# A change to a kernel

A Trainium2 kernel in raw Bass. Each change is traced through the code before it is run; then its result is given, and at the end why.

## The inputs

From the reference program:

~~~python
kernel_name = 'mk_recurrent_d1_jaxref_r4_699e76'
~~~

The reference program's inputs, by name, type and shape:

~~~text
L0_attn_x: float32 [4, 512, 512]
L0_attn_wq: float32 [2048, 512]
L0_attn_wk: float32 [512, 512]
L0_attn_wv: float32 [512, 512]
L0_attn_wo: float32 [512, 2048]
L0_ffn_gate_w: float32 [512, 1536]
L0_ffn_up_w: float32 [512, 1536]
L0_ffn_down_w: float32 [1536, 512]
L0_ffn_gate_scale: float32 [1536]
L0_ffn_up_scale: float32 [1536]
L0_ffn_down_scale: float32 [512]
~~~

## The kernel

This version passes the check below. Parts that the changes do not touch are left out, as marked.

~~~python
from contextlib import ExitStack
import concourse.bass as bass
# ... lines 3 to 8 stand in the diff
P = 128
NB, S, D = 4, 512, 512
H, HKV, DH = 16, 4, 128
FF = 1536
EPS = 1e-5
KT = D // P
TT = S // P
MT = FF // P
NG = HKV
HG = H // HKV
PT = 1 + HG
ROT = DH // 2
HALF = S // 2
BLOCKS = [(2, 0, 2, 2, 2), (2, 2, 2, 2, 2), (3, 0, HG, 3, 1), (0, 0, HG, 1, 1), (1, 0, HG, 1, 1), (0, 0, HG, 0, 1)]
NBL = len(BLOCKS)
OTILES = [(slice(0, 2), slice(HALF, S)), (slice(2, 4), slice(HALF, S)),
# ... lines 25 to 39 left out
XRING = 6
ORDER = [1, 2, 3, 0]
LGROUPS = [(0, 2), (2, 4), (4, 8), (8, 12), (12, 16)]
# ... lines 43 to 49 left out
UNITS = [(s, m) for m in range(MT) for s in (0, 1)] + [(s, m) for s in (2, 3) for m in range(MT)]
NU = len(UNITS)
UNIT = {sm: u for u, sm in enumerate(UNITS)}
TRING = 3
QK = 1 + HG
VT_AT = {(2, m): 2 * TT + m for m in range(TT)} | {(3, m): 3 * TT + m for m in range(TT)}
NV = NB * TT
VSLOT = 2
VFIRST = 4
SPILL = 4
LND = 4
DECAY_JOBS = [(2, 0), (2, 1), (0, 0), (0, 1), (1, 0), (1, 1), (3, 0), (3, 1)]
REFETCH = {2: 0, 3: 1, 4: 0, 5: 1}
VD_AT = {}
for x, t in enumerate((1, 3, 5, 7, 9, 11, 13, 15)):
# ... lines 65 to 70 stand in the diff
def attention_mlp_kernel(nc, x_nat, x_t, attn_w, wv_tab, out_w, mlp_w, scales, rope_tab, decay_tab, q_decay_tab,
                         k_decay_tab, ident_in, out):
    ctx = ExitStack()
    with ctx:
        sem = lambda name: ctx.enter_context(nc.semaphore(name))
        def sb(name, shape, dt=F32, scope=ctx):
            return scope.enter_context(nc.sbuf_tensor(name, shape, dt))
        v_dram = nc.dram_tensor("v_split", (NB, NG, P, 2, TT, DH), F32, kind="Internal").ap()
        vd_dram = nc.dram_tensor("v_decayed", (NB, NG, P, VD, 2, S), F32, kind="Internal").ap()
        xn_dram = nc.dram_tensor("xn_split", (NB, P, 2, KT, S), F32, kind="Internal").ap()
        g_dram = nc.dram_tensor("mlp_gate", (KT, P, NB * S), F32, kind="Internal").ap()
# ... lines 82 to 84 left out
        tail_sb = sb("tail_sb", [P, 2, KT, S], scope=tail)
        tail.close()
        xn0 = sb("xn0", [P, 2, KT, S], F32R)
# ... lines 88 to 90 left out
        fz0 = sb("fz0", [P, 2, S], scope=early)
# ... lines 92 to 95 left out
        vd_split = sb("vd_split", [P, 2, 2, S], F32R, scope=middle)
        v_raw = sb("v_raw", [P, 2, NG, DH], scope=middle)
        vd_sb = sb("vd_sb", [P, 2, S], scope=middle)
# ... lines 99 to 101 left out
        rope = sb("rope", [P, 2, S])
        stage_all = sb("stage", [P, 2 * KT, KT * P])
        stage = stage_all[:, 2 * KT - XRING:, :]
        assert nc.sbuf_base >= early_end + XRING * KT * P * 4
        mlp = ExitStack()
        xn12 = sb("xn12", [P, 2, 2, KT, S], F32R, scope=mlp)
        gu_w = sb("gu_w", [P, MT, 2, KT, P], F32R, scope=mlp)
        wv = sb("wv", [P, 2, KT, NG * DH], F32R, scope=mlp)
        gu_end = nc.sbuf_base
        dn_w = sb("dn_w", [P, MT, KT, P], F32R, scope=mlp)
        f_all = sb("f_all", [P, MT, S], scope=mlp)
        fsplit = sb("fsplit", [P, FRING, 2, S], F32R, scope=mlp)
        gout = sb("gout", [P, KT, S], scope=mlp)
        scale_sb = sb("scale_sb", [P, 2 * MT + KT], scope=mlp)
        stats = sb("stats", [P, NB * TT, 6], scope=mlp)
        mv = sb("mv", [P, NB * TT, 2], scope=mlp)
# ... lines 118 to 120 left out
        rstd = sb("rstd", [P, NB * TT], scope=mlp)
        nmr = sb("nmr", [P, NB * TT], scope=mlp)
# ... lines 123 to 125 left out
        rot1 = sb("rot1", [P, RRING, S])
        rot2 = sb("rot2", [P, RRING, S])
        q_r = sb("q_r", [P, 2, HG, S], F32R)
        k_r = sb("k_r", [P, 2, S], F32R)
        kn_r = sb("kn_r", [P, 2, VD, DH], F32R)
        v_r = sb("v_r", [P, 2, TT, DH], F32R)
        vd_r = sb("vd_r", [P, VD, 2, S], F32R)
        d_sb = sb("d_sb", [P, SRING, S])
        d_r = sb("d_r", [P, SRING, 2, S], F32R)
# ... lines 135 to 139 left out
        o_r = sb("o_r", [P, 2, HG, S], F32R)
        acc = sb("acc", [P, NB, KT, S])
        fin = stage_all[:].rearrange("p (u t) s -> p u t s", t=2)
        bank = [ctx.enter_context(nc.psum_tensor(f"bank{i}", [P, 512], F32)) for i in range(8)]
        down_ps = bank[0:4]
        gu_ps = bank[4:7]
        sc_ps = bank[0:3]
        o_ps = [bank[3], bank[6], bank[7], bank[3]]
        inter_ps = o_ps[0:2]
        proj_ps = [bank[4], bank[5], bank[0], bank[1], bank[2]]
        out_ps = [bank[4], bank[6], bank[5], bank[4]]
        def st_bank(n):
            return bank[7] if is_first(n) else bank[3]
        tail_ps = [bank[5], bank[0], bank[4], bank[1], bank[2], bank[6]]
        TAIL = [(0, slice(HALF, S)), (1, slice(HALF, S)), (2, slice(0, S)), (3, slice(0, S)), (0, slice(0, HALF)), (1, slice(0, HALF))]
        def tail_in(u):
            return tail_sb[:, :, u, :]
        def proj_bank(n, tile):
            return ([bank[4], bank[5], bank[6], bank[4], bank[5]] if is_first(n) else proj_ps)[tile]
        kt_ps = bank[7]
        def v_bank(v):
            return bank[4 + v] if v < TT else bank[v - TT] if v < 2 * TT else bank[7]
        def v_slot(v):
            return v_first[v % VFIRST // 2][:, v % 2] if v < 2 * TT else vs[:, v % VSLOT]
        def v_ring(v):
            return (v % VFIRST, v // VFIRST) if v < 2 * TT else (VFIRST + v % VSLOT, (v - 2 * TT) // VSLOT)
        def xn_of(s):
            return xn12[:, s - 1] if s in (1, 2) else xn0[:]
        x_in = [sem(f"x_in{i}") for i in range(XRING)]
        w_first = [sem(f"w_first{i}") for i in range(SLABS * PARTS)]
        w_in = [sem(f"w_in{i}") for i in range(WRING)]
        const_in = sem("const_in"); ident_sem = sem("ident_sem"); rope_in = sem("rope_in")
        decay_in = sem("decay_in"); k_decay_in = sem("k_decay_in"); xn_in = sem("xn_in")
        aw_in = sem("aw_in"); ow_in = sem("ow_in"); gate_out = sem("gate_out"); xn_out = sem("xn_out"); xn_out0 = sem("xn_out0")
# ... lines 174 to 179 stand in the diff
        k_exp = sem("k_exp"); k_made = sem("k_made"); k_neg = sem("k_neg"); w_ready = sem("w_ready")
        gu_done = sem("gu_done"); silu_d = sem("silu_d"); f_d = sem("f_d"); f_hi = sem("f_hi"); f_lo = sem("f_lo")
        down_d = sem("down_d"); gate_d = sem("gate_d")
        aw_hi = sem("aw_hi"); aw_lo = sem("aw_lo"); ow_hi = sem("ow_hi"); ow_lo = sem("ow_lo")
        proj_d = sem("proj_d"); turned = sem("turned"); rot_d = sem("rot_d"); qk_sum = sem("qk_sum")
        qk_hi = sem("qk_hi"); qk_lo = sem("qk_lo")
        wv_in = [sem(f"wv_in{k}") for k in range(KT)]; wv_hi = sem("wv_hi"); wv_lo = sem("wv_lo")
        v_d = sem("v_d"); v_hi = sem("v_hi"); v_lo = sem("v_lo")
        v_out = [sem(f"v_out{i}") for i in range(VFIRST + VSLOT)]; v_back = [sem(f"v_back{i}") for i in range(VSLOT)]
        raw_d = sem("raw_d"); vd_m = sem("vd_m"); vd_hi = sem("vd_hi"); vd_lo = sem("vd_lo")
        vd_out = [sem("vd_out0"), sem("vd_out1")]
        v_in = sem("v_in"); vd_in = sem("vd_in"); state_d = sem("state_d")
        kt_d = sem("kt_d"); kn_hi = sem("kn_hi"); kn_lo = sem("kn_lo")
        score_d = sem("score_d"); decayed = sem("decayed"); q_decayed = sem("q_decayed")
        d_hi = sem("d_hi"); d_lo = sem("d_lo"); d_used = sem("d_used"); st_hi = sem("st_hi"); st_lo = sem("st_lo")
        o_hi = sem("o_hi"); o_lo = sem("o_lo"); out_d = sem("out_d"); acc_d = sem("acc_d")
        fin_p = sem("fin_p"); fin_d = sem("fin_d")
        tail_out = sem("tail_out"); tail_acc = sem("tail_acc"); tail_p = sem("tail_p"); tail_d = sem("tail_d")
        block = ctx.enter_context(nc.Block())
        def ln_ps(i):
            return bank[i % TT] if i < 2 * TT else bank[7]
# ... lines 201 to 219 left out
        def _(sp):
            def load_x(i):
                if i >= XRING:
                    sp.wait_ge(ln_t, i - XRING + 1)
                sp.dma_start(stage[:, i % XRING, :], x_nat[ORDER[i // TT], :, i % TT, :]).then_inc(x_in[i % XRING], 16)
# ... lines 225 to 231 left out
            def spill_xn(s):
                sp.wait_ge(ln_lo, TT * (s + 1))
                sp.dma_start(xn_dram[ORDER[s]], xn_of(s).bitcast(F32)).then_inc(xn_out0 if s == 0 else xn_out, 16)
            def spill_last(i):
                a, k = i // 2, i % 2 * 2
                sp.wait_ge(ln_lo, NB * TT)
                sp.dma_start(xn_dram[ORDER[NB - 1], :, a, k:k + 2, :], xn0[:, a, k:k + 2, :].bitcast(F32)).then_inc(xn_out, 16)
            def store_gates(s):
                for d in range(KT):
                    sp.wait_ge(gate_d, s * KT + d + 1)
                    sp.dma_start(g_dram[d, :, bass.ts(ORDER[s], S)], gout[:, d, :]).then_inc(gate_out, 16)
# ... lines 243 to 245 left out
            def load_aw(g):
                sp.dma_start(stage[:, 0:PT, :], attn_w[g]).then_inc(aw_in, 16)
# ... lines 248 to 262 left out
                for part in range(2):
                    sp.dma_start(vs[:, r, part], v_dram[ORDER[s], :, :, part, j, :].rearrange("g p e -> p g e")).then_inc(v_back[r], 16)
            def store_vd(x, half):
                s, j = DECAY_JOBS[x]
                for g in (2 * half, 2 * half + 1):
                    y = NG * x + g
                    sp.wait_ge(vd_lo, y + 1)
                    sp.dma_start(vd_dram[ORDER[s], g, :, j], vd_split[:, y % 2].bitcast(F32)).then_inc(vd_out[y % 2], 16)
            for i in range(TT):
                load_x(i)
# ... lines 273 to 283 stand in the diff
            store_v(0)
            load_w(2)
            for v in range(1, TT + 1):
                store_v(v)
            load_w(3)
            for v in range(TT + 1, 2 * TT):
                store_v(v)
            load_w(4)
            spill_xn(0)
            for i in range(2 * TT, 3 * TT):
                load_x(i)
# ... lines 295 to 298 left out
            for i in range(3 * TT, 4 * TT):
                load_x(i)
            spill_xn(2)
            for s in (2, 3):
                store_gates(s - 2)
                for m in range(MT):
# ... lines 305 to 312 left out
                    if (s, m) == (2, MT - SPILL):
                        sp.wait_ge(ln_t, NB * TT)
                        sp.dma_start(stage[:, 0:PT, :], attn_w[0]).then_inc(aw_in, 16)
# ... lines 316 to 319 left out
            sp.dma_start(stage[:, 0:HG, :], out_w[0]).then_inc(ow_in, 16)
# ... lines 321 to 326 left out
            sp.wait_ge(v_d, NV)
# ... lines 328 to 338 left out
            def load_fin(b, u):
                if b >= 1:
                    sp.wait_ge(stored[u], 16 * b)
                sp.dma_start(fin[:, u, 0, :], x_t[u, :, bass.ts(b, S)]).then_inc(fin_ld[u], 16)
                sp.dma_start(fin[:, u, 1, :], g_dram[u, :, bass.ts(b, S)]).then_inc(fin_ld[u], 16)
            def store_fin(b, u):
                sp.wait_ge(fin_d, b * KT + u + 1)
                sp.dma_start(out[u, :, bass.ts(b, S)], fin[:, u, 0, :]).then_inc(stored[u], 16)
            def group(g, final):
                for b in range(NB):
# ... lines 349 to 364 left out
                    if b == NB - 1 and not final:
                        sp.wait_ge(aw_lo, g * PT + 2 * PT)
                        sp.dma_start(stage[:, 0:HG, :], out_w[g + 1]).then_inc(ow_in, 16)
# ... lines 368 to 385 left out
            def load_tail(u):
                tokens = slice((NB - 1) * S, NB * S)
# ... lines 388 to 391 left out
            def last_stores():
                for k, (u, cols) in enumerate(TAIL):
# ... lines 394 to 396 left out
                    sp.dma_start(out[u, :, (NB - 1) * S + cols.start:(NB - 1) * S + cols.stop],
# ... lines 398 to 408 left out
        def _(act):
            def norm(i):
                act.wait_ge(rstd_d, i // TT + 2)
                act.activation(stage[:, i % XRING, :], stage[:, i % XRING, :], ACT.Identity,
                               bias=nmr[:, i:i + 1], scale=rstd[:, i:i + 1]).then_inc(normed, 1)
            def norm_hi(i):
                s, j = divmod(i, TT)
                act.wait_ge(ln_t, i + 1)
                if i == 3 * TT:
                    act.wait_ge(xn_out0, 16)
                act.copy(xn_of(s)[:, 0, :, bass.ts(j, P)],
                         ln_ps(i)[:].rearrange("p (k c) -> p k c", k=KT)).then_inc(ln_hi, 1)
            def w_floor(q):
                m, c0, c1 = PIECES[q]
                act.wait_ge(k_exp, q + 1)
                act.activation(mag[:, c0:c1], mag[:, c0:c1], ACT.Relu, bias=floor_b[:],
                               scale=F8_SCALE).then_inc(k_made, 1)
            def silu_gate(s, m):
                u = UNIT[s, m]
                act.wait_ge(gu_done, 2 * u + 1)
                if s == 0 and m >= 2:
                    act.wait_ge(f_lo, m - 1)
                elif s >= 2:
                    act.wait_ge(f_lo, (s - 1) * MT + m + 1)
                if s == 1 and m in (KT, KT + 2):
                    act.wait_ge(v_out[2 + (m - KT) // 2], 32 * (2 * TT // VFIRST))
                dst = fz0[:, m % 2, :] if s == 0 else f_all[:, m, :]
                act.activation(dst, gu_ps[(2 * u) % 3][:], ACT.Silu, scale=scale_sb[:, m:m + 1]).then_inc(silu_d, 1)
            def fuse_hi(e):
                s, m = divmod(e, MT)
                act.wait_ge(f_d, UNIT[s, m] + 1)
# ... lines 440 to 450 left out
            def aw_split_hi(g, t):
                act.wait_ge(aw_in, g * 16 + 16)
                act.copy(aw[:, 0, t, :, :], stage[:, t, :]).then_inc(aw_hi, 1)
            def wv_split_hi(k):
                act.wait_ge(wv_in[k], 16)
                act.copy(wv[:, 0, k, :], wv_raw[:, k, :]).then_inc(wv_hi, 1)
            def v_round(v):
                act.wait_ge(v_d, v + 1)
                r, use = v_ring(v)
                if use >= 1:
                    act.wait_ge(v_out[r], 32 * use)
                if v == 2 * TT:
                    act.wait_ge(w_ready, ready(MT - 1, down=True))
                elif v in (2 * TT + 2, 2 * TT + 3):
                    act.wait_ge(raw_d, v - 2 * TT - 1)
                elif v >= 3 * TT:
                    act.wait_ge(raw_d, v - 3 * TT + 5)
                act.copy(v_slot(v)[:, 0].bitcast(F32R), v_bank(v)[:].rearrange("p (g e) -> p g e", g=NG)).then_inc(v_hi, 1)
            def vd_round(x, half):
                for g in (2 * half, 2 * half + 1):
                    y = NG * x + g
                    act.wait_ge(vd_m, y + 1)
                    if y >= 2:
# ... lines 474 to 508 stand in the diff
                silu_gate(1, m)
                if m + 2 < MT:
                    w_floor(PARTS * SLABS + m + 2 - SLABS)
                if m in (6, 7):
                    norm(2 * TT + 2 * (m - 6))
                    norm(2 * TT + 2 * (m - 6) + 1)
                if 7 <= m < 7 + TT:
                    norm_hi(2 * TT + m - 7)
            fuse_hi(MT)
            for r in range(2):
                act.wait_ge(v_out[r], 32 * (2 * TT // VFIRST))
            for s in (2, 3):
                for m in range(MT):
# ... lines 522 to 524 left out
                    silu_gate(s, m)
                    if (s, m) in VD_AT:
                        vd_round(*VD_AT[s, m])
                    if (s, m) in VT_AT:
                        v_round(VT_AT[s, m])
                    if s == 2 and m in (2, 3):
                        norm(3 * TT + 2 * (m - 2))
                        norm(3 * TT + 2 * (m - 2) + 1)
                    if s == 2 and LND <= m < LND + TT:
                        norm_hi(3 * TT + m - LND)
# ... lines 535 to 541 left out
            def ow_split_hi(g, h):
# ... lines 543 to 545 left out
                act.copy(ow[:, 0, h, :], stage[:, h, :]).then_inc(ow_hi, 1)
# ... lines 547 to 606 left out
            def step(n, g, b, start=False, edge=False, final=False, last=False):
# ... lines 608 to 625 left out
                if edge:
                    beside = {r: [lambda t=t: aw_split_hi(g + 1, t) for t in ts] for r, ts in ((0, (3, 4)),)}
# ... lines 628 to 647 left out
        def _(dve):
            def tile_stats(i):
                dve.wait_ge(x_in[i % XRING], 16 * (i // XRING + 1))
                dve.bn_stats(stats[:, i, :], stage[:, i % XRING, :]).then_inc(stats_d, 1)
            def mean_var(grp):
                i0, i1 = LGROUPS[grp]
                dve.wait_ge(stats_d, i1)
                for i in range(i0, i1):
                    dve.bn_aggr(mv[:, i, :], stats[:, i, :]).then_inc(aggr_d, 1)
                dve.wait_ge(aggr_d, i1)
# ... lines 658 to 664 stand in the diff
                dve.wait_ge(newton, c + 1)
# ... lines 666 to 680 stand in the diff
                hi, lo = (xn_of(s)[:, part, :, bass.ts(j, P)] for part in range(2))
                dve.tensor_tensor(lo, ln_ps(i)[:].rearrange("p (k c) -> p k c", k=KT), hi.bitcast(F32),
                                  ALU.subtract).then_inc(ln_lo, 1)
            def w_exponent(q):
                m, c0, c1 = PIECES[q]
                if m < SLABS:
                    dve.wait_ge(w_first[q], 16)
                else:
                    dve.wait_ge(w_in[m % WRING], 16 * ((m - SLABS) // WRING + 1))
                if m >= SLABS:
                    dve.wait_ge(w_ready, ready(m - 1, down=True))
                elif m == 1:
                    dve.wait_ge(w_ready, ready(0, down=True) if c0 >= GU else c0 // (KT * P) + 1)
                dve.tensor_scalar(mag[:, c0:c1].bitcast(I32), wst[:, m % WRING, c0:c1].bitcast(I32),
                                  EXP_MASK, None, ALU.bitwise_and).then_inc(k_exp, 1)
            def w_round(q):
                m, c0, c1 = PIECES[q]
                dve.wait_ge(k_made, q + 1)
                dve.scalar_tensor_tensor(out=wst[:, m % WRING, c0:c1], in0=mag[:, c0:c1], scalar=F8_FLOOR,
                                         in1=wst[:, m % WRING, c0:c1], op0=ALU.add, op1=ALU.subtract).then_inc(k_neg, 1)
                dve.wait_ge(k_neg, q + 1)
                if c0 < GU:
                    top = min(c1, GU)
                    dve.scalar_tensor_tensor(out=gu_w[:, m].rearrange("p a k c -> p (a k c)")[:, c0:top],
                                             in0=mag[:, c0:top], scalar=F8_FLOOR, in1=wst[:, m % WRING, c0:top],
                                             op0=ALU.add, op1=ALU.subtract).then_inc(w_ready, 1)
                if c1 > GU:
                    dve.scalar_tensor_tensor(out=dn_w[:, m].rearrange("p k c -> p (k c)"), in0=mag[:, GU:c1], scalar=F8_FLOOR,
                                             in1=wst[:, m % WRING, GU:c1], op0=ALU.add, op1=ALU.subtract).then_inc(w_ready, 1)
            def fuse(s, m):
                u = UNIT[s, m]
                f = fz0[:, m % 2, :] if s == 0 else f_all[:, m, :]
                dve.wait_ge(gu_done, 2 * u + 2)
                dve.wait_ge(silu_d, u + 1)
                dve.scalar_tensor_tensor(out=f, in0=gu_ps[(2 * u + 1) % 3][:], scalar=scale_sb[:, MT + m:MT + m + 1],
                                         in1=f, op0=ALU.mult, op1=ALU.mult).then_inc(f_d, 1)
            def wv_split_lo(k):
                dve.wait_ge(wv_hi, k + 1)
                dve.tensor_tensor(wv[:, 1, k, :], wv_raw[:, k, :], wv[:, 0, k, :].bitcast(F32), ALU.subtract).then_inc(wv_lo, 1)
            def v_rest(v):
                dve.wait_ge(v_hi, v + 1)
                dve.tensor_tensor(v_slot(v)[:, 1].bitcast(F32R), v_bank(v)[:].rearrange("p (g e) -> p g e", g=NG),
                                  v_slot(v)[:, 0], ALU.subtract).then_inc(v_lo, 1)
            def vd_mult(x, half):
                s, j = DECAY_JOBS[x]
                if half == 0:
# ... lines 727 to 730 left out
                    dve.tensor_tensor(v_raw[:, x % 2], vs[:, x % VSLOT, 0], vs[:, x % VSLOT, 1], ALU.add).then_inc(raw_d, 1)
                dve.wait_ge(raw_d, x + 1)
                for g in (2 * half, 2 * half + 1):
# ... lines 734 to 736 left out
                    dve.tensor_tensor(vd_sb[:, g % 2, :].rearrange("p (h e) -> p h e", h=HG),
                                      v_raw[:, x % 2, g, :].unsqueeze(1).broadcast_to([P, HG, DH]),
                                      k_decay[:, g, j, :].unsqueeze(2).broadcast_to([P, HG, DH]), ALU.mult).then_inc(vd_m, 1)
            def vd_rest(x, half):
                for g in (2 * half, 2 * half + 1):
                    y = NG * x + g
                    dve.wait_ge(vd_hi, y + 1)
                    dve.tensor_tensor(vd_split[:, y % 2, 1, :], vd_sb[:, y % 2, :], vd_split[:, y % 2, 0, :].bitcast(F32),
                                      ALU.subtract).then_inc(vd_lo, 1)
            def aw_split_lo(g, t):
                dve.wait_ge(aw_hi, g * PT + t + 1)
# ... lines 748 to 802 stand in the diff
                    w_round(PARTS * SLABS + m + 1 - SLABS)
                fuse(0, m)
                if m + 2 < MT:
                    w_exponent(PARTS * SLABS + m + 2 - SLABS)
                if m in (4, 5):
                    tile_stats(2 * TT + 2 * (m - 4))
                    tile_stats(2 * TT + 2 * (m - 4) + 1)
                if m == 5:
                    mean_var(3)
                if m == 6:
                    inv_std(3)
                if 7 <= m < 7 + TT:
                    norm_lo(2 * TT + m - 7)
                fuse(1, m)
            dve.wait_ge(k_decay_in, 16)
            for s in (2, 3):
                for m in range(MT):
                    if s == 2 and m < 2:
                        tile_stats(3 * TT + 2 * m)
                        tile_stats(3 * TT + 2 * m + 1)
                    if s == 2 and m == 1:
                        mean_var(4)
                    if s == 2 and m == 2:
                        inv_std(4)
                    if (s, m) in VD_AT:
                        vd_mult(*VD_AT[s, m])
                    fuse(s, m)
                    if (s, m) in VD_AT:
                        vd_rest(*VD_AT[s, m])
                    if (s, m) in VT_AT:
                        v_rest(VT_AT[s, m])
                    if s == 2 and LND <= m < LND + TT:
                        norm_lo(3 * TT + m - LND)
                    if s == 3 and AW_FROM <= m < AW_FROM + PT:
                        aw_split_lo(0, m - AW_FROM)
            def ow_split_lo(g, h):
                dve.wait_ge(ow_hi, g * HG + h + 1)
                dve.tensor_tensor(ow[:, 1, h, :], stage[:, h, :], ow[:, 0, h, :].bitcast(F32),
                                  ALU.subtract).then_inc(ow_lo, 1)
            dve.wait_ge(rope_in, 16)
            def rotate(n, r):
# ... lines 844 to 854 left out
                dve.tensor_tensor(rot1[:, r % RRING, :], proj_bank(n, r)[:], rope[:, 0, :], ALU.mult)
                dve.tensor_tensor(rot2[:, r % RRING, :], rot2[:, r % RRING, :], rope[:, 1, :],
                                  ALU.mult).then_inc(rot_d, 1)
            def qk_rest(n, r):
                dve.wait_ge(qk_hi, n * QK + r + 1)
                dst, hi = (k_r[:, 1, :], k_r[:, 0, :]) if r == 0 else (q_r[:, 1, r - 1, :], q_r[:, 0, r - 1, :])
                dve.tensor_tensor(dst, rot1[:, r % RRING, :], hi.bitcast(F32), ALU.subtract).then_inc(qk_lo, 1)
            def q_decay_head(n, h):
# ... lines 863 to 865 left out
                dve.tensor_tensor(d_sb[:, slot(e), bass.ts(h % 2, HALF)], rot1[:, (h + 1) % RRING, HALF:S],
                                  q_decay[:, h, :], ALU.mult).then_inc(q_decayed, 1)
            def kn_rest(n):
                dve.wait_ge(kn_hi, n + 1)
                dve.tensor_tensor(kn_r[:, 1, :, :], kt_ps[:, 0:HALF].rearrange("p (t e) -> p t e", t=VD),
                                  kn_r[:, 0, :, :].bitcast(F32), ALU.subtract).then_inc(kn_lo, 1)
            def st_rest(n):
                dve.wait_ge(st_hi, n + 1)
                dve.tensor_tensor(st_r[:, 1, :, :], st_bank(n)[:].rearrange("p (h e) -> p h e", h=HG),
                                  st_r[:, 0, :, :].bitcast(F32), ALU.subtract).then_inc(st_lo, 1)
# ... lines 876 to 894 left out
            def decay_block(n, t):
                j, h0, nh, i0, ni = BLOCKS[t]
# ... lines 897 to 903 left out
                dve.tensor_tensor(by_head(d_sb[:, slot(e), :]), by_head(sc_ps[t % TRING][:]),
                                  decay[:, h0:h0 + nh, i0 - j:i0 - j + ni, :], ALU.mult).then_inc(decayed, 1)
            def o_rest(n, i):
                dve.wait_ge(o_hi, n * NOT + i + 1)
                hs, qs = OTILES[i]
                dve.tensor_tensor(o_r[:, 1, hs, qs], o_ps[i][:].rearrange("p (h c) -> p h c", h=hs.stop - hs.start),
                                  o_r[:, 0, hs, qs].bitcast(F32), ALU.subtract).then_inc(o_lo, 1)
            def accumulate(n, g, b, u):
                dve.wait_ge(out_d, n * KT + KT + u + 1)
                if is_first(g):
                    dve.tensor_copy(acc[:, b, u, :], out_ps[u][:]).then_inc(acc_d, 1)
                    return
                dve.tensor_tensor(acc[:, b, u, :], out_ps[u][:], acc[:, b, u, :], ALU.add).then_inc(acc_d, 1)
            def finish(n, b, u):
                dve.wait_ge(acc_d, n * KT + KT + u + 1)
                dve.wait_ge(fin_ld[u], b * 32 + 32)
                dve.tensor_tensor(fin[:, u, 1, :], acc[:, b, u, :], fin[:, u, 1, :], ALU.mult).then_inc(fin_p, 1)
                dve.wait_ge(fin_p, b * KT + u + 1)
                dve.tensor_tensor(fin[:, u, 0, :], fin[:, u, 1, :], fin[:, u, 0, :], ALU.add).then_inc(fin_d, 1)
            def tail_piece(k):
# ... lines 924 to 927 left out
                dve.tensor_tensor(acc[:, b, u, cols], tail_ps[k][:, 0:width], acc[:, b, u, cols],
                                  ALU.add).then_inc(tail_acc, 1)
                dve.wait_ge(tail_ld[u], 32)
                dve.wait_ge(tail_acc, k + 1)
                dve.tensor_tensor(gate, acc[:, b, u, cols], gate, ALU.mult).then_inc(tail_p, 1)
                dve.wait_ge(tail_p, k + 1)
                dve.tensor_tensor(x, gate, x, ALU.add).then_inc(tail_d, 1)
            def step(n, g, b, start=False, edge=False, final=False, last=False):
# ... lines 936 to 962 left out
                if edge:
                    beside = {r: [lambda t=t: aw_split_lo(g + 1, t) for t in ts] for r, ts in ((0, (3, 4)),)}
# ... lines 965 to 983 left out
        def _(pool):
            pool.memset(floor_b[:], -F8_FLOOR).then_inc(floor_c, 1)
            pool.memset(minus_half[:], -0.5).then_inc(pow_c, 1)
            pool.wait_ge(pow_c, 1)
            def power(grp):
                i0, i1 = LGROUPS[grp]
                pool.wait_ge(var_d, grp + 1)
                pool.tensor_tensor(rs[:, 1, i0:i1], rs[:, 0, i0:i1], minus_half[:, 0:i1 - i0], ALU.pow).then_inc(pow_d, 1)
            def fuse_rest(e):
# ... lines 993 to 995 left out
                pool.tensor_tensor(fsplit[:, e % FRING, 1, :], src, fsplit[:, e % FRING, 0, :].bitcast(F32),
                                   ALU.subtract).then_inc(f_lo, 1)
# ... lines 998 to 1010 left out
            def decayed_rest(n, e):
                pool.wait_ge(d_hi, n * NEL + e + 1)
                pool.tensor_tensor(d_r[:, slot(e), 1, :], d_sb[:, slot(e), :],
                                   d_r[:, slot(e), 0, :].bitcast(F32), ALU.subtract).then_inc(d_lo, 1)
            def projections(n, beside={}):
                for r in range(QK):
# ... lines 1017 to 1019 left out
                    pool.tensor_tensor(rot1[:, r % RRING, :], rot1[:, r % RRING, :], rot2[:, r % RRING, :],
                                       ALU.add).then_inc(qk_sum, 1)
# ... lines 1022 to 1025 left out
            def finish(n, b, u):
                pool.wait_ge(acc_d, n * KT + KT + u + 1)
                pool.wait_ge(fin_ld[u], b * 32 + 32)
                pool.tensor_tensor(fin[:, u, 1, :], acc[:, b, u, :], fin[:, u, 1, :], ALU.mult).then_inc(fin_p, 1)
                pool.wait_ge(fin_p, b * KT + u + 1)
                pool.tensor_tensor(fin[:, u, 0, :], fin[:, u, 1, :], fin[:, u, 0, :], ALU.add).then_inc(fin_d, 1)
# ... lines 1032 to 1044 left out
                            2: [lambda: fuse_rest(first + 4), lambda: fuse_rest(first + 5)],
                            3: [lambda: fuse_rest(first + 6), lambda: fuse_rest(first + 7)],
                            4: [lambda: fuse_rest(first + 8), lambda: fuse_rest(first + 9)],
                            QK: [lambda: fuse_rest(first + 10), lambda: fuse_rest(first + 11)]})
            for t in range(HEAD):
                decayed_rest(0, SC + t)
            run_steps(pool, step)
        @block.tensor
        def _(pe):
            def products(dst, pairs, start=True, stop=True):
                for x, (a, b) in enumerate(pairs):
# ... lines 1056 to 1078 stand in the diff
                elif v in (2 * TT, 3 * TT):
                    pe.wait_ge(ln_lo, v + TT)
                else:
                    pe.wait_ge(v_lo, v)
                v_part(v, range(len(SPLIT))).then_inc(v_d, 1)
            def ln_transpose(i):
                pe.wait_ge(normed, i + 1)
                if TT <= i < 2 * TT:
                    pe.wait_ge(ln_lo, i - TT + 1)
                elif i in (2 * TT, 3 * TT):
                    pe.wait_ge(v_lo, i)
                elif i > 2 * TT:
                    pe.wait_ge(ln_lo, i)
                for k in range(KT):
                    last = pe.transpose(ln_ps(i)[:, bass.ts(k, P)], stage[:, i % XRING, bass.ts(k, P)], ident[:])
# ... lines 1094 to 1099 left out
            def gate_up_half(u, side, part):
                s, m = UNITS[u]
                return products(gu_ps[(2 * u + side) % 3][:], [(gu_w[:, m, side, k, :], xn_of(s)[:, part, k, :]) for k in range(KT)],
                                start=(part == 0), stop=(part == 1))
            def gate_up(u):
                s, m = UNITS[u]
                for side in range(2):
                    if s == 0:
                        pe.wait_ge(w_ready, 2 * m + side + 1 if m < SLABS else ready(m))
                    elif m == 0:
                        pe.wait_ge(ln_lo, TT * (s + 1))
                    free_bank(2 * u + side)
                    for part in range(2):
                        last = gate_up_half(u, side, part)
                    last.then_inc(gu_done, 1)
            def down(e):
                s, m = divmod(e, MT)
                pe.wait_ge(f_lo, e + 1)
                if s == 0:
                    pe.wait_ge(w_ready, ready(m, down=True))
                if e == 0:
                    pe.wait_ge(v_lo, 2 * TT)
                elif m == 0:
                    pe.wait_ge(gate_d, s * KT)
                for d in range(KT):
# ... lines 1125 to 1146 stand in the diff
                gate_up(UNIT[1, m])
                if 7 <= m < 7 + TT:
                    ln_transpose(2 * TT + m - 7)
                if m >= FLAG:
                    down(m - FLAG)
            for m in range(MT - FLAG, MT):
                down(m)
            for s in (2, 3):
                for m in range(MT):
                    gate_up(UNIT[s, m])
                    if (s, m) in VT_AT:
# ... lines 1158 to 1161 left out
            def project(n, tile, g_edge=None):
# ... lines 1163 to 1180 left out
                products(proj_bank(n, tile)[:], [(aw[:, a, tile, k, :], xn0[:, c, k, :])
                                            for a, c in SPLIT for k in range(KT)]).then_inc(proj_d, 1)
            def transpose_k(n):
# ... lines 1184 to 1188 left out
                for j in range(VD):
                    last = pe.transpose(kt_ps[:, bass.ts(j, P)], rot1[:, 0, bass.ts(j, P)], ident[:])
                last.then_inc(kt_d, 1)
            def state(n):
# ... lines 1193 to 1195 left out
                for j in range(VD):
                    last = products(st_bank(n)[:], [(kn_r[:, a, j, :], vd_r[:, j, c, :]) for a, c in SPLIT],
                                    start=(j == 0), stop=(j == VD - 1))
                last.then_inc(state_d, 1)
            def inter(n):
# ... lines 1201 to 1205 left out
                for x in range(QD):
                    pe.wait_ge(d_lo, n * NEL + x + 1)
                    tile = inter_ps[x][:].rearrange("p (h c) -> p h c", h=2)
                    for h in range(2):
                        last = products(tile[:, h, :], [(st_r[:, a, 2 * x + h, :], d_r[:, slot(x), c, bass.ts(h, HALF)])
                                                        for a, c in SPLIT], start=(h == 0), stop=False)
# ... lines 1212 to 1219 left out
            def scores(n, t):
                j, h0, nh, i0, ni = BLOCKS[t]
# ... lines 1222 to 1227 left out
                products(sc_ps[t % TRING][:], [(k_r[:, a, bass.ts(j, P)], q_r[:, c, h0:h0 + nh, i0 * P:(i0 + ni) * P])
                                               for a, c in SPLIT]).then_inc(score_d, 1)
            def times_v(n, t):
                j, h0, nh, i0, ni = BLOCKS[t]
                e = SC + t
                pairs = lambda cols: [(v_r[:, a, j, :], d_r[:, slot(e), c, cols]) for a, c in SPLIT]
# ... lines 1234 to 1243 left out
                else:
                    x = OF_BLOCK[t]
                    products(o_ps[x][:], pairs(slice(0, S)), start=t in (3, 5), stop=t in ODONE).then_inc(d_used, 1)
            def last_out_projection(n):
                pe.wait_ge(acc_d, n * KT + KT)
                for k, (u, cols) in enumerate(TAIL):
# ... lines 1250 to 1253 left out
                    products(tail_ps[k][:, 0:cols.stop - cols.start], [(ow[:, a, h, bass.ts(u, P)], o_r[:, c, h, cols])
                                                                       for h in range(HG) for a, c in SPLIT]).then_inc(tail_out, 1)
            def out_projection(n, g, u):
# ... lines 1257 to 1262 left out
                products(out_ps[u][:], [(ow[:, a, h, bass.ts(u, P)], o_r[:, c, h, :])
                                        for h in range(HG) for a, c in SPLIT]).then_inc(out_d, 1)
# ... lines 1265 to 1314 left out
def _constants():
# ... lines 1316 to 1318 left out
    angle = (np.arange(S, dtype=f)[:, None] * inv[None, :]).astype(f).T.astype(np.float64)
# ... lines 1320 to 1330 left out
    return rope, c(decay), c(q_decay), c(k_decay), np.eye(P, dtype=f)
def kernel(L0_attn_x, L0_attn_wq, L0_attn_wk, L0_attn_wv, L0_attn_wo, L0_ffn_gate_w, L0_ffn_up_w, L0_ffn_down_w,
# ... lines 1333 to 1339 left out
    x_t = c(x.reshape(NB * S, KT, P).transpose(1, 2, 0))
# ... lines 1341 to 1355 left out
    out = nc.dram_tensor("out_t", (KT, P, NB * S), F32, kind="ExternalOutput").ap()
# ... lines 1357 to 1359 left out
    return got.reshape(D, NB, S).transpose(1, 2, 0)
~~~

## The check

Each version is built for the chip and then run in the instruction-level simulator with its race detector on. The run must end, and the outputs must be finite and agree with the reference within bounds. A version can fail by a data race, a semaphore race, a deadlock, NaN or inf, wrong values, a read of memory that it has not written, or a refusal by the build. The simulator fills memory that was never written with NaN and refuses most reads of bytes that still belong to an earlier tile.

## Change 1, to the kernel above

~~~diff
--- before.py
+++ after.py
@@ -3,6 +3,7 @@
 from concourse import mybir
 F32 = mybir.dt.float32
 F32R = mybir.dt.float32r
+BF16 = mybir.dt.bfloat16
 I32 = mybir.dt.int32
 ALU = mybir.AluOpType
 ACT = mybir.ActivationFunctionType
@@ -65,6 +66,8 @@
     for half in range(2):
         VD_AT[2 + (t + half) // MT, (t + half) % MT] = (x, half)
 AW_FROM = 6
+WARM = 14
+WARM_MORE = 4
 EXP_MASK = 0x7F800000
 F8_SCALE = 1.5 * 2.0**20
 F8_FLOOR = 1.5 * 2.0**14
@@ -174,6 +177,7 @@
         fin_ld = [sem(f"fin_ld{u}") for u in range(KT)]
         stored = [sem(f"stored{u}") for u in range(KT)]
         tail_ld = [sem(f"tail_ld{u}") for u in range(KT)]; tail_stored = sem("tail_stored")
+        warm_d = sem("warm_d")
         stats_d = sem("stats_d"); aggr_d = sem("aggr_d"); var_d = sem("var_d"); pow_c = sem("pow_c"); pow_d = sem("pow_d")
         floor_c = sem("floor_c"); newton = sem("newton"); rstd_d = sem("rstd_d")
         normed = sem("normed"); ln_t = sem("ln_t"); ln_hi = sem("ln_hi"); ln_lo = sem("ln_lo")
@@ -273,11 +277,11 @@
             sp.dma_start(ident[:], ident_in).then_inc(ident_sem, 16)
             for k in range(KT):
                 sp.dma_start(wv_raw[:, k, :], wv_tab[:, k, :]).then_inc(wv_in[k], 16)
+            for i in range(TT, 2 * TT):
+                load_x(i)
             load_piece(0)
             load_piece(1)
             sp.dma_start(scale_sb[:], scales).then_inc(const_in, 16)
-            for i in range(TT, 2 * TT):
-                load_x(i)
             sp.dma_start(k_decay[:], k_decay_tab).then_inc(k_decay_in, 16)
             for q in range(2, SLABS * PARTS):
                 load_piece(q)
@@ -474,35 +478,30 @@
                         act.wait_ge(vd_out[y % 2], 16 * (y // 2))
                     act.copy(vd_split[:, y % 2, 0, :], vd_sb[:, y % 2, :]).then_inc(vd_hi, 1)
             act.preload_act_table(ACT.Silu)
-            for k in range(KT - 1):
+            norm_hi(0)
+            for k in range(KT):
                 wv_split_hi(k)
-            norm_hi(0)
-            wv_split_hi(KT - 1)
             for i in range(1, TT):
+                norm_hi(i)
+            for v in range(TT):
+                v_round(v)
+            for i in range(TT, 2 * TT):
                 norm_hi(i)
             act.wait_ge(floor_c, 1)
             w_floor(0)
             w_floor(1)
-            for v in range(TT - 1):
+            v_round(TT)
+            w_floor(2)
+            w_floor(3)
+            for v in range(TT + 1, 2 * TT):
                 v_round(v)
-            for i in range(TT, 2 * TT):
-                norm(i)
             act.wait_ge(const_in, 16)
             silu_gate(0, 0)
-            v_round(TT - 1)
-            for i in range(TT, 2 * TT):
-                norm_hi(i)
-            w_floor(2)
-            w_floor(3)
+            w_floor(4)
             fuse_hi(0)
-            v_round(TT)
-            w_floor(4)
-            v_round(TT + 1)
+            silu_gate(1, 0)
             w_floor(5)
-            v_round(TT + 2)
             w_floor(6)
-            v_round(TT + 3)
-            silu_gate(1, 0)
             for m in range(1, MT):
                 silu_gate(0, m)
                 fuse_hi(m)
@@ -658,7 +657,7 @@
                 dve.tensor_scalar(rs[:, 0, i0:i1], mv[:, i0:i1, 1], EPS, None, ALU.add).then_inc(var_d, 1)
             def inv_std(grp):
                 i0, i1 = LGROUPS[grp]
-                c = 3 * grp
+                c = 2 * grp + max(0, grp - 3)
                 guess = rs[:, 1, i0:i1]
                 dve.wait_ge(pow_d, grp + 1)
                 dve.tensor_tensor(rs[:, 2, i0:i1], guess, rs[:, 0, i0:i1], ALU.mult).then_inc(newton, 1)
@@ -666,15 +665,18 @@
                 dve.scalar_tensor_tensor(out=rs[:, 3, i0:i1], in0=rs[:, 2, i0:i1], scalar=-0.5, in1=guess,
                                          op0=ALU.mult, op1=ALU.mult).then_inc(newton, 1)
                 dve.wait_ge(newton, c + 2)
+                done = rstd_d if i1 <= 2 * TT else newton
                 dve.scalar_tensor_tensor(out=rstd[:, i0:i1], in0=rs[:, 3, i0:i1], scalar=1.5, in1=guess,
-                                         op0=ALU.add, op1=ALU.mult).then_inc(newton, 1)
+                                         op0=ALU.add, op1=ALU.mult).then_inc(done, 1)
+                if i1 <= 2 * TT:
+                    return
                 dve.wait_ge(newton, c + 3)
                 dve.scalar_tensor_tensor(out=nmr[:, i0:i1], in0=mv[:, i0:i1, 0], scalar=-1.0, in1=rstd[:, i0:i1],
                                          op0=ALU.mult, op1=ALU.mult).then_inc(rstd_d, 1)
             def norm(i):
-                dve.wait_ge(rstd_d, 1 if i < LGROUPS[0][1] else 2)
-                dve.tensor_scalar(stage[:, i % XRING, :], stage[:, i % XRING, :], rstd[:, i:i + 1], nmr[:, i:i + 1],
-                                  ALU.mult, ALU.add).then_inc(normed, 1)
+                dve.wait_ge(rstd_d, 1 if i < LGROUPS[0][1] else 2 if i < LGROUPS[1][1] else 3)
+                dve.tensor_scalar(stage[:, i % XRING, :], stage[:, i % XRING, :], mv[:, i, 0:1], rstd[:, i:i + 1],
+                                  ALU.subtract, ALU.mult).then_inc(normed, 1)
             def norm_lo(i):
                 s, j = divmod(i, TT)
                 dve.wait_ge(ln_hi, i + 1)
@@ -748,55 +750,50 @@
                 dve.tensor_tensor(aw[:, 1, t, :, :],
                                   stage[:, t, :].rearrange("p (k c) -> p k c", k=KT),
                                   aw[:, 0, t, :, :].bitcast(F32), ALU.subtract).then_inc(aw_lo, 1)
-            tile_stats(0)
-            tile_stats(1)
-            mean_var(0)
-            tile_stats(2)
-            inv_std(0)
-            tile_stats(3)
-            mean_var(1)
-            norm(0)
-            norm(1)
-            inv_std(1)
-            norm(2)
-            norm(3)
-            wv_split_lo(0)
-            wv_split_lo(1)
-            norm_lo(0)
-            wv_split_lo(2)
-            wv_split_lo(3)
-            for i in range(1, TT):
+            dve.memset(acc[:, 0, 0, :], 0.0).then_inc(warm_d, 1)
+            dve.wait_ge(pow_c, 1)
+            for grp in range(2):
+                i0, i1 = LGROUPS[grp]
+                for i in range(i0, i1):
+                    tile_stats(i)
+                mean_var(grp)
+                inv_std(grp)
+                for i in range(i0, i1):
+                    norm(i)
+            for i in range(TT):
                 norm_lo(i)
+            for k in range(KT):
+                wv_split_lo(k)
+            for i in range(TT, 2 * TT):
+                tile_stats(i)
+            mean_var(2)
+            inv_std(2)
+            for i in range(TT, 2 * TT):
+                norm(i)
+            v_rest(0)
+            for i in range(TT, 2 * TT):
+                norm_lo(i)
+            for v in range(1, TT):
+                v_rest(v)
             w_exponent(0)
             w_exponent(1)
-            tile_stats(TT)
-            tile_stats(TT + 1)
+            v_rest(TT)
             w_round(0)
-            tile_stats(TT + 2)
-            tile_stats(TT + 3)
-            mean_var(2)
-            v_rest(0)
-            inv_std(2)
             w_round(1)
-            for v in range(1, TT):
-                v_rest(v)
             w_exponent(2)
             w_exponent(3)
+            v_rest(TT + 1)
+            w_round(2)
+            w_round(3)
+            for v in range(TT + 2, 2 * TT):
+                v_rest(v)
+            w_exponent(4)
             dve.wait_ge(const_in, 16)
             fuse(0, 0)
-            for i in range(TT, 2 * TT):
-                norm_lo(i)
-            w_round(2)
-            w_round(3)
-            w_exponent(4)
-            v_rest(TT)
             w_round(4)
             w_exponent(5)
-            v_rest(TT + 1)
+            w_exponent(6)
             w_round(5)
-            v_rest(TT + 2)
-            w_exponent(6)
-            v_rest(TT + 3)
             fuse(1, 0)
             for m in range(1, MT):
                 if m + 1 < MT:
@@ -1056,23 +1053,30 @@
                     last = pe.matmul(dst, a, b, start=start and x == 0, stop=stop and x == len(pairs) - 1)
                 return last
             SPLIT = [(0, 0), (0, 1), (1, 0)]
-            def v_part(v, parts):
+            def v_part(v, parts, end=len(SPLIT) - 1):
                 s, j = divmod(v, TT)
                 for x in parts:
                     a, c = SPLIT[x]
                     last = products(v_bank(v)[:], [(xn_of(s)[:, a, k, bass.ts(j, P)], wv[:, c, k, :]) for k in range(KT)],
-                                    start=x == 0, stop=x == len(SPLIT) - 1)
+                                    start=x == 0, stop=x == end)
                 return last
             def v_first_high(v):
                 pe.wait_ge(ln_hi, v + 1)
-                if v == 0:
-                    pe.wait_ge(wv_hi, KT)
-                v_part(v, (0,))
+                for k in range(KT):
+                    if v == 0:
+                        pe.wait_ge(wv_hi, k + 1)
+                    pe.matmul(v_bank(v)[:], xn_of(0)[:, 0, k, bass.ts(v, P)], wv[:, 0, k, :], start=k == 0, stop=False)
+            def v_first_low(v):
+                pe.wait_ge(ln_lo, v + 1)
+                v_part(v, (2,), end=1)
             def v_first_rest(v):
                 if v == 0:
                     pe.wait_ge(wv_lo, KT)
-                pe.wait_ge(ln_lo, v + 1)
-                v_part(v, (1, 2)).then_inc(v_d, 1)
+                v_part(v, (1,), end=1).then_inc(v_d, 1)
+            def warm_up(count):
+                for _ in range(count):
+                    pe.matmul(bank[7][:], acc[:, 0, 0, 0:P // 2].bitcast(BF16), acc[:, 0, 0, 0:S // 2].bitcast(BF16),
+                              start=True, stop=True)
             def v_tile(v):
                 if v < 2 * TT:
                     pe.wait_ge(ln_lo, v + 1)
@@ -1125,22 +1129,26 @@
                     last = products(down_ps[d][:], [(dn_w[:, m, d, :], fsplit[:, e % FRING, part, :]) for part in range(2)],
                                     start=(m == 0), stop=(m == MT - 1))
                 last.then_inc(down_d, 1)
+            pe.wait_ge(warm_d, 1)
+            warm_up(WARM)
             pe.wait_ge(ident_sem, 16)
             ln_transpose(0)
             ln_transpose(1)
+            warm_up(WARM_MORE)
             v_first_high(0)
             ln_transpose(2)
-            v_first_high(1)
             ln_transpose(3)
-            v_first_high(2)
-            v_first_high(3)
+            for v in range(1, TT):
+                v_first_high(v)
+            for v in range(TT):
+                v_first_low(v)
             for v in range(TT):
                 v_first_rest(v)
-            gate_up(UNIT[0, 0])
             for i in range(TT, 2 * TT):
                 ln_transpose(i)
             for v in range(TT, 2 * TT):
                 v_tile(v)
+            gate_up(UNIT[0, 0])
             gate_up(UNIT[1, 0])
             for m in range(1, MT):
                 gate_up(UNIT[0, m])
~~~

### Trace

**Step 1. The diff in order.**
- `BF16`, `WARM = 14`, `WARM_MORE = 4` and semaphore `warm_d` are new.
- SP: `load_x(4..7)` moves ahead of `load_piece(0)`, `load_piece(1)` and the `scale_sb` load.
- ACT: startup is reordered. `norm_hi(0)` leads, `norm(4..7)` leaves ACT, and `v_round`, `w_floor` and `silu_gate` change order.
- DVE `inv_std`: base `c` changes, `nmr` is skipped for groups 0 to 2, and `rstd` then increments `rstd_d`. `norm` uses `mv` and `rstd`, with subtract then mult.
- DVE startup: memset of `acc[:, 0, 0, :]`, then a new order of stats, norms, `norm_lo`, `v_rest`, `w_exponent` and `w_round`.
- PE: `v_part` gains `end`, `v_first_low` is new, `warm_up` writes bank 7, and `gate_up(UNIT[0, 0])` moves after the v tiles.

**Step 2. SP order.** `load_x(6)` waits `ln_t >= 1` and `load_x(7)` waits `ln_t >= 2`. Could the weight pieces behind them starve those waits? Transposes 0 and 1 need `normed` 1 and 2, `ident_sem` and `warm_d`. DVE reaches `norm(0)` and `norm(1)` from x tiles 0 and 1 only, plus `power(0)`. Nothing there needs a piece, so SP moves on.

**Step 3. Newton counts.** Groups 0, 1 and 2 have `c` = 0, 2, 4 and add two to `newton` each, leaving 6. Group 3 has c = 6+0 = 6, with waits 7, 8, 9 and three increments. Group 4 has c = 8+1 = 9, with waits 10, 11, 12. `rstd_d` ends the groups at 1, 2, 3, 4, 5. ACT `norm(8)` waits 8//4+2 = 4 and `norm(12)` waits 5, both correct. DVE `norm(4)` waits 3. The formula (x − mean)·rstd equals the old one, and `mv[:, i, 0:1]` is a legal [P, 1] pointer scalar, written by `bn_aggr` before the `aggr_d` wait.

**Step 4. Warm-up operands.** The memset increments `warm_d` and PE waits for 1. Columns 0:64 of fp32 become 128 bf16 and columns 0:256 become 512, so the output is [128, 512] fp32, one bank. The bits are zero, so the values are finite. Bank 7 is next written by `v_first_high(3)` with `start=k == 0`, on the same in-order PE, and nobody reads the warm result. `acc` may share bytes with an `mlp` buffer; the closing lines 123 to 125 and sizes such as `FRING` are left out, so the exact neighbour cannot be formed. If it is `f_all`, ACT's first write there waits `v_d` or `gu_done`, after all warm-ups. If it is `dn_w` or `gu_w`, DVE's first write follows `norm_lo(2)`, which needs `ln_hi` 3, hence `ln_t` 3, hence a PE instruction behind `WARM_MORE`. Only an overlap with `stats`, `wv` or a DMA target would stay open.

**Step 5. Early v tiles.** In `v_first_high(0)`, k = 0..3 wait `wv_hi` 1..4, and `start` is only at k = 0. `v_first_low` takes part 2 (xn low, wv high), with x == 0 false and `end=1` not matching, so no start or stop. `v_first_rest` takes part 1 with `stop` at x == 1. Banks 4, 5, 6 and 7 each hold one group. All three products are present and `v_d` counts four.

**Step 6. Banks 0 to 3.** `ln_transpose(4)` waits `ln_lo >= 1` and writes bank 0, read last by `norm_lo(0)`. `v_tile(4)` writes bank 0 after `ln_lo >= 5`. This is guarded. `gate_up(UNIT[0, 0])` writes banks 4 and 5 through `free_bank`, whose lines are left out.

**Step 7. The shape of the weight pieces.** The loop at m = 1 calls `w_exponent(PARTS * SLABS + m + 2 - SLABS)` for slab 3, following a startup that ended at piece 6, so it must be 7: SLABS·(PARTS−1) = 4. SP's first `load_w` is `load_w(2)`, so SLABS = 2 and PARTS = 3. Pieces 0 to 5 are slabs 0 and 1, and piece 6 is slab 2. PE's `2 * m + side + 1 if m < SLABS` puts gate 0, up 0, gate 1, up 1 at `w_ready` 1..4. The branch `ready(0, down=True) if c0 >= GU` for m == 1 puts down 0 before down 1. So piece 4 is down 0 and piece 5 is down 1, and `w_ready` is 5 after `w_round(4)` and 6 after `w_round(5)`.

**Step 8. The DVE tail of the startup, by hand.** The new order is `w_round(2)`, `w_round(3)`, v rests, `w_exponent(4)`, `fuse(0, 0)`, `w_round(4)`, `w_exponent(5)`, `w_exponent(6)`, `w_round(5)`.
- `w_exponent(5)`: m == 1, waits `ready(0, down=True)` = 5, met by `w_round(4)`.
- `w_exponent(6)`: m = 2, takes `if m >= SLABS: dve.wait_ge(w_ready, ready(m - 1, down=True))`, that is `ready(1, down=True)`.

What value is that? The body of `ready` is left out, but `down(1)` on PE waits the same value before reading `dn_w[:, 1]`, and `w_exponent(6)` overwrites the single `mag` that down 1 lives in. It must be 6. The sixth increment comes only from `w_round(5)`, the next instruction group on this same DVE queue. No other engine increments `w_ready`. DVE waits on itself for ever.

The old order had `w_round(5)`, then `v_rest(TT + 2)`, then `w_exponent(6)`, so the wait was met there. ACT's `w_floor(5)` and `w_floor(6)` cannot help, because `k_made` is not the blocked semaphore.

**Step 9. A second possible cycle.** ACT `v_round(5)` needs `v_out[1] >= 32`, from `store_v(1)`, which SP issues after `load_w(2)`. If `load_w(2)` waits for slab 0's slot to be free, slab 0 now needs down 0, `w_round(4)`, which sits behind `v_rest(5)` on DVE. In the old order `v_rest(4)` preceded `w_round(4)`, but `v_rest(5)` did not. `WRING` and that wait are left out, so this stays possible only. Either way the outcome is the same kind.

**Step 10. Weighing.** The counts, the v splits and the warm-up operands hold up. The aliasing of `acc` stays partly unseen. The DVE self-wait at `w_exponent(6)` ahead of `w_round(5)` holds on every schedule. The forecast is a hang in the startup, before `fuse(1, 0)`.

Verdict before the run: it deadlocks (chance of passing: 4 in 100).

### Result

The version deadlocked.

~~~text
DeadlockException: Deadlock detected!
simulate(): machine quiescent with 57 timeline(s) still parked — deadlock:
  core 0 I-103: parked on SemWait { wait: SyncWait { sync_type: semaphore, id: 155, ant_name: Some("w_ready"), wait_mode: sem_ge_imm, wait_value: Some(6), wait_reg: None }, receive_overhead_ns: 0 }
  core 0 I-2281: parked on SemWait { wait: SyncWait { sync_type: semaphore, id: 155, ant_name: Some("w_ready"), wait_mode: sem_ge_imm, wait_value: Some(6), wait_reg: None }, receive_overhead_ns: 7 }
  core 0 I-4086: parked on SemWait { wait: SyncWait { sync_type: semaphore, id: 159, ant_name: Some("f_hi"), wait_mode: sem_ge_imm, wait_value: Some(2), wait_reg: None }, receive_overhead_ns: 35 }
[cut]
~~~

## Trying a fix

Step 8 found this fault: the two parked waits on `w_ready` for 6 fit `w_exponent(6)` on DVE and, likely, SP's load of a later slab. The sixth increment sits in `w_round(5)`, queued behind the wait. The repair puts `w_round(5)` first; the message is cut.

~~~diff
--- before.py
+++ after.py
@@ -793,6 +793,6 @@
             w_round(4)
             w_exponent(5)
+            w_round(5)
             w_exponent(6)
-            w_round(5)
             fuse(1, 0)
             for m in range(1, MT):
~~~

`w_round(5)` needs `k_made` 6, from ACT's `w_floor(5)` after `silu_gate(1, 0)`, and neither needs piece 6. `w_ready` then reaches 6 before `w_exponent(6)` waits, and the loop's `w_round(6)` still finds its exponent made. No count changes. The cycle of step 9 looks absent if DVE did reach this wait. What remains is that the memset of `acc` may overlap a buffer in early use, whose layout is partly left out. Chance of passing: 83 in 100.

The patched version passed the check.

The pass confirms that `w_round(5)` ahead of `w_exponent(6)` lets the startup end; the patched version was not run on a chip. The patch cures the fault and gives up none of the change, since `w_exponent(6)` had to wait for `w_round(5)` anyway. By the printed waits, `w_exponent(6)` could also follow `fuse(1, 0)`. That SP holds one of the parks rests on left-out lines, which is why the try says "likely".

## Why change 1 failed

The rule comes from the code: a wait on one queue must not need an increment issued later on that queue. Before the change, `w_round(5)` and `v_rest(TT + 2)` preceded `w_exponent(6)`, so the wait found its count already supplied. A chip would hang too (not run), since the Trainium skill (PSUM — Partial Sum Buffer) gives the Vector queue as strict FIFO.

The trace in hindsight. The verdict before the run was right, and step 8 decided it. Step 7 inferred `SLABS`, `PARTS` and the piece order from printed loops, because `PIECES` and `ready` are left out; the message's value agrees with it. Step 9 guessed at a wait of `load_w(2)`, whose lines are left out. The patched version still runs `v_rest(TT + 1)` ahead of `w_round(4)` and keeps SP's order, so that second cycle does not exist in the simulator. Step 4's "Only" is too narrow: DVE also writes `mv` and `rstd` before `ln_t` reaches 3, so an overlap with either would have stayed open too. Its doubt about what `acc` overlaps is likewise closed for the simulator, because the memset and both warm-ups stay in the patched version.

To carry over. When calls on one in-order queue are reordered, tally each semaphore's increments before every wait on it, and check that the increment a wait needs is not issued later on that same queue and does not itself need, through another queue, something that is.
